# A change to a kernel

A Trainium2 kernel in raw Bass. Each change is traced through the code before it is run; then its result is given, and at the end why.

## The inputs

The reference program's inputs, by name, type and shape:

~~~text
x: float32 [8, 256, 256]
ctx_1024: float32 [8, 120, 256]
g_xattn: float32 [1]
g_ffn: float32 [1]
L0_xattn_w_q: float32 [256, 1024]
L0_xattn_w_kv: float32 [256, 2048]
L0_xattn_w_out: float32 [1024, 256]
L0_xattn_b_out: float32 [256]
L0_ffn_W1: float32 [8, 1024, 256]
L0_ffn_W2: float32 [8, 256, 1024]
L0_ffn_Wr: float32 [8, 256]
~~~

## The kernel

This version passes the check below. Parts that the changes do not touch are left out, as marked.

~~~python
from contextlib import ExitStack
import numpy as np
import concourse.bass as bass
from concourse import mybir
ALU = mybir.AluOpType
ACT = mybir.ActivationFunctionType
AX = mybir.AxisListType
F32 = mybir.dt.float32
F16 = mybir.dt.float16
BF16 = mybir.dt.bfloat16
I32 = mybir.dt.int32
U32 = mybir.dt.uint32
P = 128
B, N, D = 8, 256, 256
M = 120
HEADS, DH = 16, 64
INNER = HEADS * DH
E, DFF = 8, 1024
T = B * N
B_TOKENS = N
KC = D // P
NT = N // P
TT = T // P
PAIRS = HEADS // 2
HP = PAIRS // 2
UNITS = 4
IC = INNER // P
FC = DFF // P
TOPK = 2
TILES = TOPK * T // P + E - 1
# ... lines 31 to 37 stand in the diff
UP_W = 2.0 ** 14
UP_X = 2.0 ** 10
DOWN_Q = 2.0 ** -18
DOWN_KV = 2.0 ** -23
UP_H = 2.0 ** 6
LN_UP_P = float(np.log(4096.0))
EXPONENT = 0x7F800000
HALF_EXPONENT = float(127 << 22)
# ... lines 46 to 65 stand in the diff
SUMS = (1, 3,)
IDENT, CONSTS = 5, 9
BOUNDS = ("Actx", "Awk", "Awq", "A3")
FOUND = ("FE", "FL")
ONCE = {**{name: 0 for name in BOUNDS}, "FE": EARLY_B - 1, "FL": B - 1}
PIECES = (((M, B * M),), ((0, INNER // 2), (INNER // 2, INNER)), ((0, INNER // 2), (INNER // 2, INNER)),
          ((0, INNER // 2), (INNER // 2, INNER)), ((0, D // 2), (D // 2, D)))
class Jobs:
    def __init__(self):
        self.taken = self.positions(PRODUCT_ORDER)
        self.full = self.positions(FULL_ORDER)
        self.high = self.positions(HIGH_ORDER, ("XT", 0))
        self.free = self.positions(FREE_ORDER)
        self.before = {}
# ... lines 80 to 86 left out
    def positions(order, without=None):
        at = {}
        first, last = -max(d for _, d in order), B - min(d for _, d in order)
# ... lines 90 to 102 left out
JOBS = Jobs()
def run_tiles(eng, step):
    for t in range(LISTED, TILES - 1):
        step(t, t % 2, (t + 1) % XG, (t + 1) // XG, False)
    step(TILES - 1, (TILES - 1) % 2, None, None, True)
# ... lines 108 to 114 left out
def build(nc, x, ctxT, wq, wkv, wo, bo, gx, gf, w1, w2, wr, out, xn2_dram, table, w1_dram):
    ctx = ExitStack()
    with ctx:
        def sem(name):
            return ctx.enter_context(nc.semaphore(name))
        def sb(name, shape, dt, scope=ctx):
            return scope.enter_context(nc.sbuf_tensor(name, shape, dt))
# ... lines 122 to 138 left out
        tile_id = sb("tile_id", [P, TILES + 1], F32)
        base = [sb(f"base{i}", [P, E], F32) for i in range(2)]
        onesb = sb("onesb", [P, P], BF16)
        diag = sb("diag", [P, 2, P + 1], BF16)
        amc = sb("amc", [P, 2 * E], F32)
        pw12 = sb("pw12", [P, 2, E], F32)
        upw = [sb(f"upw{i}", [P, 2], F32) for i in range(2)]
        small8 = sb("small8", [P, 12, E], F32)
        small8i = sb("small8i", [P, 2, E], I32)
        blk = [sb(f"blk{i}", [P, 1], I32) for i in range(2)]
        expert_of = sb("expert_of", [P, TILES], I32)
        z_scale = sb("z_scale", [P, TILES], F32)
        h_scale = sb("h_scale", [P, TILES], F32)
        y_scale = sb("y_scale", [P, TILES], F32)
        row_of = sb("row_of", [P, TILES], I32)
        gate_y = sb("gate_y", [P, TILES], F32)
        expert_f = sb("expert_f", [P, TILES], F32)
        add_wait = sb("add_wait", [P, TILES + 1], I32)
        found = sb("found", [P, ENTRY * P], F32)
        by_expert = sb("by_expert", [P, TILES - EARLY, E], F32)
        one_hot = sb("one_hot", [P, TILES - EARLY, E], F32)
        att = ctx.enter_context(ExitStack())
        qT, kT = [None] * 2, [None] * 2
        def heads(i):
            qT[i] = sb(f"qT{i}", [P, 2, PAIRS, N], F16, att)
            kT[i] = sb(f"kT{i}", [P, 2, PAIRS, M], F16, att)
        w1_hi = sb("w1_hi", [P, KC * DFF], F16, att)
        wkvs = sb("wkvs", [P, 2, KC, 2 * INNER], F16, att)
        ctxs = sb("ctxs", [P, 2, KC, B * M], F16, att)
        ln_a = sb("ln_a", [P, 4, TT], F32, att)
        mv = sb("mv", [P, TT, 2], F32, att)
        ln_scale = sb("ln_scale", [P, TT], F32, att)
        ln_shift = sb("ln_shift", [P, TT], F32, att)
        wqs = sb("wqs", [P, 2, KC, INNER], F16, att)
        heads(0)
# ... lines 174 to 197 left out
        ln_b = sb("ln_b", [P, 4, NT], F32, att)
        minus_half = sb("minus_half", [P, TT], F32, att)
        top = sb("top", [P, NT, 8], F32, att)
        chosen = sb("chosen", [P, NT, TOPK, E], F32, att)
        mask = sb("mask", [P, NT, E], F16, att)
        slot_e = sb("slot_e", [P, NT, E], F32, att)
        slot_m = chosen
        slot = [sb(f"slot{i}", [P, NT, TOPK], I32, att) for i in range(2)]
        ratio = sb("ratio", [P, 2, NT], F32, att)
        entry = [sb(f"entry{i}", [P, NT, TOPK, ENTRY], F32, att) for i in range(2)]
        att.close()
        xsT = [sb(f"xsT{i}", [P, 2, KC, P], F16) for i in range(2)]
        yt = [sb(f"yt{i}", [P, D], F32) for i in range(XG)]
        w1_tile = [sb(f"w1_tile{i}", [P, 2, KC, DFF], F16) for i in range(XG)]
        hT = [sb(f"hT{i}", [P, 2, FC, P], F16) for i in range(2)]
        hf = [sb(f"hf{i}", [P, DFF], F32) for i in range(2)]
        xg = [sb(f"xg{i}", [P, D], F32) for i in range(XG)]
        turn_over = sb("turn_over", [P, TILES], F32)
        raw = w2s[:].rearrange("p e s c d -> p (e s c d)").bitcast(F32)
        pad = raw[:, 13824:13824 + ENTRY * P // 2].rearrange("p (r c) -> p r c", c=ENTRY)
        diag5 = raw[:, 14848:14848 + 5 * P // 2].bitcast(BF16).rearrange("p (i n) -> p i n", n=P)
        raw_k, raw_q, raw_v = (raw[:, 2048 * i:2048 * i + 2048].rearrange("p (k n) -> p k n", k=KC) for i in range(3))
        raw_o = raw[:, 6144:8192].rearrange("p (k n) -> p k n", k=IC)
        raw_ctx = raw[:, 8192:8192 + KC * B * M].rearrange("p (k n) -> p k n", k=KC)
        ctx32 = [xn2[i][:, 0:KC * M].rearrange("p (k m) -> p k m", k=KC) for i in range(2)]
        xnT32 = xn2T[:].rearrange("p t k n -> p (t k n)")
        x_rest = [raw[:, 10240 + D * (t - NT):10240 + D * (t - NT + n)].rearrange("p (t d) -> p t d", d=D) for t, n in RESTS]
        def pb(name):
            return ctx.enter_context(nc.psum_tensor(name, [P, 512], F32))
        max_pair = ctx.enter_context(nc.psum_tensor("max_pair", [P, 2, 512], F32))
        max_bank = [max_pair[:, i, :] for i in range(2)]
        st_bank = [pb(f"st_bank{i}") for i in range(2)]
        o_bank = pb("o_bank")
        j_bank = [pb(f"j_bank{i}") for i in range(JOB_BANKS)]
        s_bank, z_bank = max_bank, st_bank
# ... lines 233 to 239 left out
        w_high = [[sem(f"w_high{i}_{j}") for j in range(len(PIECES[i]))] for i in range(5)]
        w_low = [[sem(f"w_low{i}_{j}") for j in range(len(PIECES[i]))] for i in range(5)]
# ... lines 242 to 317 left out
        def half(i, part, lo, hi):
            first = INNER if i == 3 else 0
            return (ctxs, wkvs, wqs, wkvs, wos)[i][:, part, :, first + lo:first + hi]
        block = ctx.enter_context(nc.Block())
        @block.sync
        def _(sp):
# ... lines 324 to 356 left out
            def load_tile(b, t):
                if b != B - 1:
                    return
                if t == 0:
                    sp.wait_ge(experts_done, 1)
                    sp.wait_ge(w1_out, 32 * E)
                    for name in ("Ka", "Kb", "Va", "Vb", "Q0", "Q1", "Q2", "Q3"):
# ... lines 364 to 368 left out
                e = sp.value_load(expert_of[0:1, t:t + 1], min_val=0, max_val=E - 1)
# ... lines 370 to 429 left out
            for t in range(LISTED, TILES):
# ... lines 431 to 433 left out
            for i in range(2):
                sp.wait_ge(y_added[i], 16 * ((TILES + 1 - i) // 2))
        @block.gpsimd
        def _(pool):
            chain = Chain(pool, pool_chain)
            pool.memset(ident[:], 0.0).then_inc(pool_chain, 1)
            pool.memset(onesb[:], 1.0).then_inc(ident_done, 1)
            pool.memset(minus_half[:], -0.5).then_inc(ident_done, 1)
            pool.memset(diag[:, :, P:P + 1], 1e-30).then_inc(ident_done, 1)
            pool.iota(seg[:], [[T, E]], base=0, channel_multiplier=0,
# ... lines 444 to 446 left out
            pool.affine_select(out=ident[:], in_=ident[:], compare_op=ALU.not_equal, fill=1.0, base=0,
# ... lines 448 to 465 left out
                chain.n += 1
                chain.link(pool.tensor_tensor(scale, y, a, ALU.mult))
                pool.tensor_tensor(shift, c, scale, ALU.mult).then_inc(norm_scales, 1)
            def constants(b):
                if b:
                    return
                pool.memset(upper[:], 1.0).then_inc(pool_chain, 1)
                pool.memset(ones[:], 1.0).then_inc(const_done, 1)
                pool.iota(iota8[:], [[1, E]], base=0, channel_multiplier=0,
                          allow_small_or_imprecise_dtypes=True).then_inc(const_done, 1)
                pool.iota(token[:], [[P, TT]], base=0, channel_multiplier=1,
                          allow_small_or_imprecise_dtypes=True).then_inc(const_done, 1)
                pool.iota(row_id[:], [[0, 1]], base=0, channel_multiplier=1,
                          allow_small_or_imprecise_dtypes=True).then_inc(const_done, 1)
                pool.iota(tile_id[:], [[1, TILES + 1]], base=0, channel_multiplier=0,
                          allow_small_or_imprecise_dtypes=True).then_inc(const_done, 1)
                pool.iota(add_wait[:].rearrange("p (k i) -> p k i", i=2), [[16, (TILES + 1) // 2], [0, 2]], base=0,
                          channel_multiplier=0, allow_small_or_imprecise_dtypes=True).then_inc(const_done, 1)
                pool.memset(pad, 0.0).then_inc(pool_chain, 1)
                pool.memset(sel[:], 0.0).then_inc(pool_chain, 1)
                chain.n += 3
                pool.wait_ge(pool_chain, chain.n)
                for h in range(2):
                    ins = pool.iota(pad[64 * h:64 * h + 64, :, 0], [[1, 64]], base=T + 64 * h, channel_multiplier=0,
                                    allow_small_or_imprecise_dtypes=True)
                    if h == 0:
                        chain.link(ins)
                ins.then_inc(const_done, 1)
                pool.wait_ge(const_done, CONSTS - 2)
                pool.affine_select(out=upper[:], in_=upper[:], compare_op=ALU.is_gt, fill=0.0, base=0,
                                   pattern=[[1, P]], channel_multiplier=-1).then_inc(const_done, 1)
                for row in (0, 4, 64, 68):
                    ins = pool.affine_select(out=sel[:], in_=sel[:], compare_op=ALU.not_equal, fill=1.0, base=-row,
                                             pattern=[[-1, HP], [0, M]], channel_multiplier=1)
# ... lines 500 to 543 left out
            def split_low(q, i, k):
                if not 0 <= q < E:
                    return
                pool.wait_ge((w1_high, w2_high)[i][k // 2], q + 1)
                c = 512 * k
                chunk = stage[i][:, c:c + 512]
                chain.link(pool.tensor_scalar(chunk, chunk, upw[q % 2][:, i:i + 1], None, ALU.mult))
                if i == 0:
                    pool.tensor_tensor(w1_lo[:, k], chunk, w1_hi[:, c:c + 512], ALU.subtract).then_inc(w1_low[k], 1)
                else:
                    pool.tensor_tensor(w2_part(q, 1, c), chunk, w2_part(q, 0, c), ALU.subtract).then_inc(w2_low[k], 1)
            def weight_low(b, i, j):
                if b:
                    return
                lo, hi = PIECES[i][j]
                raw = RAWS[i][:, :, lo:hi]
# ... lines 560 to 562 left out
                n = (hi - lo) // WEIGHT_PARTS
                for c in range(0, hi - lo, n):
                    part = raw[:, :, c:c + n]
                    chain.link(pool.tensor_scalar(part, part, up[:, i:i + 1], None, ALU.mult))
                    ins = pool.tensor_tensor(half(i, 1, lo + c, lo + c + n), part, half(i, 0, lo + c, lo + c + n), ALU.subtract)
                    if c + n < hi - lo:
                        chain.link(ins)
                ins.then_inc(w_low[i][j], 1)
            def find_rows(b, late):
                if b != (EARLY_B, B)[late] - 1:
                    return
                n = (EARLY, TILES - EARLY)[late]
# ... lines 575 to 577 left out
                if late:
                    pool.wait_ge(job_full, JOBS.fulled("FE", EARLY_B - 1))
                pool.indirect_dma_start(out=found[0:n, :], out_offset=None, in_=table_b,
                                        in_offset=bass.IndirectOffsetOnAxis(blk[late][0:n, :], 0)).then_inc(found_in, 16)
            def gather(t):
                rows = EARLY_B * N if t < EARLY else T + P
                if t == 0:
                    for name in ("Q0", "Q1", "Q2", "Q3"):
                        pool.wait_ge(job_full, JOBS.fulled(name, B - 1))
                if t in (0, EARLY):
                    pool.wait_ge(rows_done, 1 + (t > 0))
                    for i in range(NT):
                        pool.wait_ge(xn2_out[i], 16 * ((B if t else EARLY_B) + 1))
                if t >= XG:
                    pool.wait_ge(xs_full, t - XG + 1)
                pool.indirect_dma_start(out=xg[t % XG][:], out_offset=None, in_=xn2_dram[0:rows],
                                        in_offset=bass.IndirectOffsetOnAxis(row_of[:, t:t + 1], 0)).then_inc(xg_in[t % XG], 16)
            def add(t):
                rows = EARLY_B * N if t < EARLY else T + P
                if t in (0, EARLY):
                    for i in range(NT):
                        pool.wait_ge(x2_out[i], 16 * ((B if t else EARLY_B) + i))
                most = 16 * ((t + 1) // 2)
                if t in (1, 2):
                    pool.wait_ge(y_added[1 - t % 2], most)
                elif t:
                    if t in (3, EARLY):
                        pool.wait_ge(turns_done, 1 + (t == EARLY))
                    turn = pool.value_load(add_wait[0:1, t + 1:t + 2], min_val=most - 16, max_val=most)
                    pool.wait_ge(y_added[1 - t % 2], turn)
                    pool.tensor_tensor(turn_over[:, t:t + 1], row_id[:], row_id[:], ALU.mult)
                if t >= 2:
                    pool.wait_ge(y_added[t % 2], 16 * (t // 2))
                pool.wait_ge(y_done, t + 1)
                pool.indirect_dma_start(out=out[0:rows], out_offset=bass.IndirectOffsetOnAxis(row_of[:, t:t + 1], 0),
                                        in_=yt[t % XG][:], in_offset=None, compute_op=ALU.add).then_inc(y_added[t % 2], 16)
            def tile_gather(b, t):
                if b == B - 1:
                    gather(t)
            def tile_add(b, t):
                if b == B - 1:
                    add(t)
            for p in range(-8, B + 3):
                p_low(p + 6, 2, 1)
                scatter(p + 4, 1)
                norm2_factors(p + 5)
# ... lines 624 to 631 stand in the diff
                p_low(p + 7, 0, 0)
                tile_add(p + 1, 4)
                find_rows(p + 4, 1)
                tile_gather(p + 6, 3)
                tile_add(p + 4, 3)
                tile_add(p + 1, 5)
                p_low(p + 7, 0, 1)
                tile_gather(p + 7, 0)
                tile_gather(p + 7, 1)
                tile_gather(p + 4, 9)
                tile_add(p + 5, 0)
                constants(p + 8)
                split_low(p + 7 if p else E, 1, 2)
                tile_add(p, 7)
                split_low(p + 7 if p else E, 1, 3)
# ... lines 647 to 664 left out
                split_low(E - 1 if p == 0 else E, 1, 2)
                split_low(E - 1 if p == 0 else E, 1, 3)
# ... lines 667 to 669 left out
            for t in range(LISTED - 1, TILES):
                if t + XG + 1 < TILES:
# ... lines 672 to 674 left out
        def _(act):
# ... lines 676 to 686 left out
            def weight_high(b, i, j):
                if b:
                    return
                lo, hi = PIECES[i][j]
                act.wait_ge(up_done[min(i, 3)], 1 if i < 3 else i - 2)
                nc.scalar.activation(half(i, 0, lo, hi), RAWS[i][:, :, lo:hi], ACT.Copy,
# ... lines 693 to 771 left out
            def norm2(b):
# ... lines 773 to 775 left out
                if b:
                    act.wait_ge(job_full, JOBS.fulled("X2T", b - 1))
# ... lines 778 to 812 left out
            def split_high(q, i, k):
# ... lines 814 to 823 left out
                else:
                    if q < 5:
# ... lines 826 to 828 left out
                        for name in {1: ("Ka", "Kb"), 2: ("Q0", "Q1", "Q2", "Q3"), 3: ("Va", "Vb")}.get(piece, ()):
# ... lines 830 to 959 left out
        def _(dve):
# ... lines 961 to 968 left out
            def constants(b):
# ... lines 970 to 975 left out
                chain.link(nc.vector.tensor_copy(base[0][:], seg[:]))
# ... lines 977 to 1001 left out
            def attn_scales(b, i):
# ... lines 1003 to 1012 left out
                for j in range(i, i + n):
                    if j in SUMS:
                        root = pw[:, j:j + 1]
                        chain.link(nc.vector.tensor_scalar(root.bitcast(I32), root.bitcast(I32), 0.5, HALF_EXPONENT, ALU.mult, ALU.add))
                        chain.link(nc.vector.tensor_scalar(root.bitcast(U32), root.bitcast(U32), EXPONENT, None, ALU.bitwise_and))
                nc.vector.tensor_scalar(up[:, i:i + n].bitcast(I32), pw[:, i:i + n].bitcast(I32), -1.0, UP_W_OVER, ALU.mult,
# ... lines 1019 to 1042 left out
            def weight_low(b, i, j):
                if b:
                    return
                lo, hi = PIECES[i][j]
                dve.wait_ge(w_high[i][j], 1)
                nc.vector.scalar_tensor_tensor(out=half(i, 1, lo, hi), in0=RAWS[i][:, :, lo:hi], scalar=up[:, i:i + 1],
                                               in1=half(i, 0, lo, hi), op0=ALU.mult, op1=ALU.subtract).then_inc(w_low[i][j], 1)
            def all_max(name, b, dst):
                src = j_bank[JOBS.bank(name, b)]
                dve.wait_ge(job_full, JOBS.fulled(name, b))
                nc.vector.tensor_reduce(dst, src[:].rearrange("p (i n) -> p i n", n=P), AX.X, ALU.max).then_inc(job_free, 1)
                dve.wait_ge(job_free, JOBS.freed(name, b))
            def low(dst, src, high, scale, inc):
                if scale == 1.0:
                    ins = nc.vector.tensor_tensor(dst, src, high, ALU.subtract)
                else:
                    ins = nc.vector.scalar_tensor_tensor(out=dst, in0=src, scalar=scale, in1=high,
# ... lines 1060 to 1124 left out
            def norm2_rows(b):
                if not 0 <= b < B:
                    return
                if b:
                    dve.wait_ge(job_full, JOBS.fulled("LG", b - 1))
                src = bank_full("X2T", b)
                nc.vector.tensor_copy(xn2T[:].rearrange("p t k n -> p (t k n)"), src[:]).then_inc(job_free, 1)
            def weight_scales(q):
# ... lines 1133 to 1138 left out
                nc.vector.tensor_scalar(up2.bitcast(I32), power.bitcast(I32), -1.0, UP_W_OVER, ALU.mult, ALU.add).then_inc(upw_done, 1)
            def slots(b):
                if not 0 <= b < B:
                    return
                src = bank_full("RK", b)
                chain.link(nc.vector.tensor_tensor(slot_e[:], src[:, 0:2 * E].rearrange("p (t e) -> p t e", t=NT),
                                                   base[b % 2][:].unsqueeze(1).to_broadcast([P, NT, E]), ALU.add))
                nc.vector.tensor_tensor(base[1 - b % 2][:], src[:, 2 * E:3 * E], base[b % 2][:], ALU.add).then_inc(job_free, 1)
            def choose(b):
                if not 0 <= b < B:
                    return
                src = bank_full("LG", b)
# ... lines 1151 to 1163 left out
                dve.wait_ge(job_free, JOBS.freed("LG", b))
                if b:
                    dve.wait_ge(job_full, JOBS.fulled("RK", b - 1))
# ... lines 1167 to 1184 left out
            def split_low(q, i, k):
                if not 0 <= q < E:
                    return
                dve.wait_ge((w1_high, w2_high)[i][k // 2], q + 1)
                c = 512 * k
                to, high, done = (w1_lo[:, k], w1_hi[:, c:c + 512], w1_low[k]) if i == 0 else \
                    (w2_part(q, 1, c), w2_part(q, 0, c), w2_low[k])
                nc.vector.scalar_tensor_tensor(out=to, in0=stage[i][:, c:c + 512], scalar=upw[q % 2][:, i:i + 1], in1=high,
                                               op0=ALU.mult, op1=ALU.subtract).then_inc(done, 1)
# ... lines 1194 to 1227 left out
            def count_tiles(b, late, stage):
                if b != (EARLY_B, B)[late] - 1:
                    return
                (count_of_each, count_before, place_tiles)[stage](b, late)
            def count_of_each(b, late):
                chain.link(nc.vector.tensor_tensor(cnt, base[(b + 1) % 2][:], seg[:], ALU.subtract))
# ... lines 1234 to 1259 left out
            def part(late):
                return slice(EARLY, TILES) if late else slice(0, EARLY)
            def tile_experts(b, late):
                if b != (EARLY_B, B)[late] - 1:
                    return
                c = part(late)
                n = c.stop - c.start
                chain.link(nc.vector.tensor_tensor(by_expert[:, 0:n], upto.unsqueeze(1).to_broadcast([P, n, E]),
                                                   tile_id[:, 0:n].unsqueeze(2).to_broadcast([P, n, E]), ALU.is_le))
                chain.link(nc.vector.tensor_reduce(expert_f[:, c], by_expert[:, 0:n], AX.X, ALU.add))
                nc.vector.tensor_scalar(expert_of[:, c], expert_f[:, c], float(E - 1), None, ALU.min).then_inc(experts_done, 1)
            def add_turns(b, late):
                if b != B - 1:
                    return
                c = part(late)
                n, lo = c.stop - c.start, max(c.start, 1)
                own = by_expert[:, 0:n, 0]
                dve.wait_ge(const_done, CONSTS)
                chain.link(nc.vector.scalar_tensor_tensor(out=own, in0=expert_f[:, c], scalar=float(E) - 0.5, in1=tile_id[:, c],
                                                          op0=ALU.is_gt, op1=ALU.mult))
                chain.link(nc.vector.tensor_tensor(expert_f[:, c], expert_f[:, c], own, ALU.add))
                own = by_expert[:, 0:c.stop - lo, 0]
                chain.link(nc.vector.tensor_tensor(own, expert_f[:, lo:c.stop], expert_f[:, lo - 1:c.stop - 1], ALU.is_equal))
                nc.vector.scalar_tensor_tensor(out=add_wait[:, lo + 1:c.stop + 1], in0=own, scalar=-16.0, in1=add_wait[:, lo + 1:c.stop + 1],
                                               op0=ALU.mult, op1=ALU.add).then_inc(turns_done, 1)
            def by_tile(vec, dst, n):
                chain.link(nc.vector.tensor_tensor(by_expert[:, 0:n], one_hot[:, 0:n], vec.unsqueeze(1).to_broadcast([P, n, E]),
                                                   ALU.mult))
                chain.link(nc.vector.tensor_reduce(dst, by_expert[:, 0:n], AX.X, ALU.add))
            def tile_scales(b, late, stage):
                if b != B - 1:
                    return
                (expert_scales, up_scales, down_scales)[stage](late)
            def expert_scales(late):
                c, power1, power2 = part(late), pw12[:, 0, :], pw12[:, 1, :]
                n = c.stop - c.start
                dve.wait_ge(experts_done, 1 + late)
                chain.link(nc.vector.tensor_tensor(one_hot[:, 0:n], iota8[:].unsqueeze(1).to_broadcast([P, n, E]),
                                                   expert_of[:, c].unsqueeze(2).to_broadcast([P, n, E]), ALU.is_equal))
                if not late:
                    chain.link(nc.vector.reciprocal(h8, power1))
# ... lines 1301 to 1312 left out
            def row_ids(b, late):
                if b != (EARLY_B, B)[late] - 1:
                    return
                src, c = bank_full(FOUND[late], b), part(late)
                nc.vector.tensor_copy(row_of[:, c], src[:, 0:c.stop - c.start]).then_inc(rows_done, 1)
                nc.vector.tensor_copy(gate_y[:, c], src[:, 64:64 + c.stop - c.start]).then_inc(job_free, 1)
            def tile_gates(b, late):
# ... lines 1320 to 1322 left out
                dve.wait_ge(job_free, JOBS.freed(FOUND[late], (EARLY_B, B)[late] - 1))
# ... lines 1324 to 1350 left out
            for p in range(-3, B + 25):
# ... lines 1352 to 1364 left out
                tile_experts(p - 8, 1)
                norm_o(p, 1, 0)
                tile_h_low(p - 1, 0, 1)
                weight_max(p + 3, 2)
                row_max(p + 1, 1)
                tile_scales(p, 0, 2)
                add_residual(p - 1, 1)
                tile_scales(p - 21, 1, 0)
                tile_h_low(p - 22, 8, 0)
                x_low(p + 2)
                tile_low(p - 21, 8)
                tile_gates(p, 0)
                add_residual(p - 1, 0)
                tile_low(p - 1, 2)
                count_tiles(p - 7, 1, 2)
                tile_h_low(p - 1, 1, 0)
                tile_h_low(p - 1, 1, 1)
# ... lines 1382 to 1394 stand in the diff
                x_stats(p + 2, 1)
                weight_max(p + 3, 0)
                weight_scales(p + 1)
                tile_scales(p - 21, 1, 1)
                weight_low(p + 1, 1, 0)
                weight_low(p + 1, 2, 1)
                count_tiles(p - 6, 1, 0)
                count_tiles(p - 6, 1, 1)
# ... lines 1403 to 1408 stand in the diff
                weight_low(p, 4, 1)
                tile_gated(p - 3, 2)
                split_low(p + 1, 0, 0)
                o_low(p, 1, 0)
                tile_gated(p - 24, 8)
                tile_gated(p - 1, 0)
                attn_scales(p + 3, 2)
                v_low(p + 1, 0)
                tile_h_low(p, 0, 0)
                norm_o(p, 3, 0)
                q_low(p + 2, 0)
                tile_low(p - 1, 3)
                tile_h_low(p - 1, 2, 0)
                split_low(p + 1, 0, 2)
                tile_gated(p - 23, 7)
                q_low(p + 2, 3)
                weight_max(p + 2, 4)
                tile_low(p - 21, 9)
                x_stats(p + 1, 2)
                norm2_rows(p - 1)
                tile_low(p - 9, 7)
                tile_h_low(p - 21, 7, 0)
                weight_low(p, 3, 1)
                tile_gated(p - 21, 6)
                attn_scales(p + 3, 0)
                norm_o(p, 3, 1)
                tile_gated(p - 1, 1)
                q_low(p + 2, 1)
                tile_h_low(p - 11, 6, 1)
# ... lines 1438 to 1445 stand in the diff
                o_low(p, 0, 0)
                tile_h_low(p - 22, 8, 1)
                row_ids(p - 22, 1)
                constants(p + 3)
                norm_o(p + 1, 0, 0)
                split_low(p + 1, 1, 1)
                tile_h_low(p - 1, 2, 1)
                tile_h_low(p - 21, 7, 1)
                tile_h_low(p - 24, 9, 1)
                tile_h_low(p - 7, 5, 1)
                tile_gates(p - 23, 1)
                add_turns(p - 24, 1)
                tile_low(p - 25, 10)
# ... lines 1459 to 1464 stand in the diff
                tile_gated(p - 7, 4)
                tile_low(p - 1, 4)
                add_turns(p - 1, 0)
                weight_low(p + 2, 1, 1)
                k_low(p + 2, 1)
                tile_gated(p - 6, 3)
                tile_scales(p - 22, 1, 2)
                tile_gated(p - 10, 5)
            def step(t, par, buf, before, last):
                if not last:
                    xs_rest(t + 1, 1 - par)
                for a in range(2):
                    h_split(t, a, par)
                y_gated(t - 1, (TILES - 2) % XG if last else (buf - 2) % XG)
            run_tiles(dve, step)
            y_gated(TILES - 1, (TILES - 1) % XG)
        @block.tensor
        def _(pe):
            pe.wait_ge(ident_done, IDENT)
            def three(out, lhs, rhs):
                n = len(lhs)
                for i in range(n):
                    for a, c in ((0, 0), (0, 1), (1, 0)):
                        ins = pe.matmul(out, lhs[i](a), rhs[i](c), start=(i == 0 and a + c == 0),
                                        stop=(i == n - 1 and a == 1))
                return ins
            def plain(out, lhs, rhs):
                for i in range(len(lhs)):
                    ins = pe.matmul(out, lhs[i], rhs[i], start=(i == 0), stop=(i == len(lhs) - 1))
                return ins
            def bank_free(name, b):
                if (name, b) in JOBS.before:
                    pe.wait_ge(job_free, JOBS.freed(*JOBS.before[name, b]))
                return j_bank[JOBS.bank(name, b)]
# ... lines 1499 to 1504 stand in the diff
                dst = bank_free("XT", b)
                pe.wait_ge(xn_done, b + 1)
                for kc in range(KC):
                    for t in range(NT):
                        ins = pe.transpose(dst[:, (kc * NT + t) * P:(kc * NT + t + 1) * P],
                                           xin[:, t, kc * P:(kc + 1) * P], ident[:])
                ins.then_inc(job_full, 1)
            def k_product(b, i):
                if not 0 <= b < B:
                    return
                dst = bank_free("K" + "ab"[i], b)
                if b == 0:
                    pe.wait_ge(ctx32_done, 1)
                    pe.wait_ge(raw_in[1], 16)
# ... lines 1519 to 1521 left out
                for q in range(4):
                    c = 4 * i + q
                    if b == 0:
                        ins = plain(dst[:, q * M:(q + 1) * M], [raw_k[:, kc, c * P:(c + 1) * P] for kc in range(KC)],
                                    [ctx32[0][:, kc, :] for kc in range(KC)])
                        continue
                    ins = three(dst[:, q * M:(q + 1) * M],
# ... lines 1529 to 1531 left out
            def v_product(b, i):
                if not 0 <= b < B:
                    return
                dst = bank_free("V" + "ab"[i], b)
                if b == 0:
                    pe.wait_ge(ctx32_done, 2)
                    pe.wait_ge(raw_in[3], 16)
                    plain(dst[0:M, :], [ctx32[1][:, kc, :] for kc in range(KC)],
# ... lines 1540 to 1545 left out
                three(dst[0:M, :], [lambda a, kc=kc: ctxs[:, a, kc, b * M:b * M + M] for kc in range(KC)],
                      [lambda a, kc=kc: wkvs[:, a, kc, c:c + 512] for kc in range(KC)]).then_inc(job_full, 1)
            def q_product(b, i):
                if not 0 <= b < B:
                    return
                dst = bank_free(f"Q{i}", b)
# ... lines 1552 to 1556 left out
                for q in range(2):
                    c = 2 * i + q
                    if b == 0:
                        ins = plain(dst[:, q * N:(q + 1) * N], [raw_q[:, kc, c * P:(c + 1) * P] for kc in range(KC)],
                                    [xnT32[:, kc * N:(kc + 1) * N] for kc in range(KC)])
                        continue
                    ins = three(dst[:, q * N:(q + 1) * N],
# ... lines 1564 to 1566 left out
            def o_T(b, t, i):
                if not 0 <= b < B:
                    return
                dst = bank_free(f"OT{t}" + "ab"[i], b)
                pe.wait_ge(norm_done, 2 * (UNITS * b + 2 * i + 1) + t + 1)
                for q in range(4):
                    c = (4 * i + q) * P
                    ins = pe.transpose(dst[:, q * P:(q + 1) * P], o[t][:, c:c + P], ident[:])
                ins.then_inc(job_full, 1)
            def max_T(b, hf):
                if not 0 <= b < B:
                    return
                dst = bank_free(f"MT{hf}", b)
                pe.wait_ge(max_read, 4 * b + 2 * hf + 2)
                for t in range(NT):
                    ins = pe.matmul(dst[:, t * P:(t + 1) * P], nmp[hf][:, t, :], identb[:], start=True, stop=True)
                ins.then_inc(job_full, 1)
            def weight_maxima(q):
                if not 0 <= q < E:
                    return
                dst = bank_free("AM", q)
                pe.wait_ge(diag_done, q + 1)
                pe.matmul(dst[:, 0:2 * (P + 1)], onesb[:], diag[:].rearrange("p i n -> p (i n)"), start=True,
                          stop=True).then_inc(job_full, 1)
            def attn_maxima(b, i):
# ... lines 1592 to 1595 left out
                dst, n = bank_free(BOUNDS[i], 0), 1 + (i == 3)
                pe.wait_ge(bound_done[i], n)
                pe.matmul(dst[:, 0:n * P], onesb[:], diag5[:, i:i + n, :].rearrange("p i n -> p (i n)"), start=True,
                          stop=True).then_inc(job_full, 1)
            def out_product(b, t, i):
# ... lines 1601 to 1603 left out
                dst = bank_free(name, b) if i == 0 else j_bank[JOBS.bank(name, b)]
# ... lines 1605 to 1608 left out
                for ic in range(4 * i, 4 * i + 4):
                    for a, c in ((0, 0), (0, 1), (1, 0)):
                        ins = pe.matmul(dst[:, 0:D], oT[t][:, a, ic, :], wos[:, c, ic, :], start=(ic + a + c == 0),
# ... lines 1612 to 1614 left out
            def norm2_T(b):
                if not 0 <= b < B:
                    return
                dst = bank_free("X2T", b)
                pe.wait_ge(xn2_done, 2 * b + 2)
                for t in range(NT):
                    for kc in range(KC):
                        c = (t * KC + kc) * P
                        ins = pe.transpose(dst[:, c:c + P], xn2[t][:, kc * P:(kc + 1) * P], ident[:])
                ins.then_inc(job_full, 1)
            def logits(b):
                if not 0 <= b < B:
                    return
                dst = bank_free("LG", b)
                pe.wait_ge(small_in, 64)
                pe.wait_ge(job_free, JOBS.freed("X2T", b))
                for t in range(NT):
                    for kc in range(KC):
                        ins = pe.matmul(dst[:, t * E:t * E + E], xn2T[:, t, kc, :], wrs[:, kc, :], start=(kc == 0),
                                        stop=(kc == KC - 1))
                ins.then_inc(job_full, 1)
            def ranks(b):
                if not 0 <= b < B:
                    return
                dst = bank_free("RK", b)
                pe.wait_ge(mask_done, b + 1)
                pe.matmul(dst[:, 0:E], upper[:], mask[:, 0, :], start=True, stop=True)
                pe.matmul(dst[:, E:2 * E], ones[:], mask[:, 0, :], start=True, stop=False)
                pe.matmul(dst[:, E:2 * E], upper[:], mask[:, 1, :], start=False, stop=True)
                for t in range(NT):
                    ins = pe.matmul(dst[:, 2 * E:3 * E], ones[:], mask[:, t, :], start=(t == 0), stop=(t == 1))
                ins.then_inc(job_full, 1)
            def row_scores(b, n):
# ... lines 1648 to 1654 left out
                for name in (("Ka", "Q0", "Q1"), ("Kb", "Q2", "Q3"))[hf]:
# ... lines 1656 to 1687 left out
            def values(b, u, t):
                if not 0 <= b < B:
                    return
                g = UNITS * b + u
                for h in range(2):
                    pe.wait_ge(pT_low[h], g + 1)
                pe.wait_ge(job_free, JOBS.freed(("Va", "Vb")[u // 2], b))
                if 2 * g + t:
                    pe.wait_ge(norm_done, 2 * g + t)
                ps = pT[g % 2]
                for h in range(2):
                    for i in range(2):
                        c, head = 2 * h + i, 2 * (2 * u + i) + h
                        n = i * N + t * P
                        ins = three(o_bank[:, c * (DH + 1):(c + 1) * (DH + 1)], [lambda a: ps[:, a, h, n:n + P]],
                                    [lambda a: v[b % 2][:, a, head, :]])
                ins.then_inc(av_full, 1)
            def find_T(b, late):
                if b != (EARLY_B, B)[late] - 1:
                    return
                n = (EARLY, TILES - EARLY)[late]
                dst = bank_free(FOUND[late], b)
                pe.wait_ge(found_in, 16 * (1 + late))
                f = found[0:n, :].rearrange("t (r c) -> t r c", c=ENTRY)
                pe.transpose(dst[:, 0:n], f[:, :, 0], ident[0:n, 0:n])
                pe.transpose(dst[:, 64:64 + n], f[:, :, 1], ident[0:n, 0:n]).then_inc(job_full, 1)
# ... lines 1714 to 1722 left out
            def expert(t):
                return pe.value_load(expert_of[0:1, bass.ds(t, 1)], min_val=0, max_val=E - 1)
# ... lines 1725 to 1750 left out
                    rows_T(t, t % 2, t % XG, t // XG)
            def tile_up(b, t, a):
                if b == B - 1:
                    up_half(t, a, t % 2, t % XG, t // XG)
            def tile_down(b, t):
                if b != B - 1:
                    return
                if t == 0:
                    pe.wait_ge(experts_done, 1)
                    pe.wait_ge(norm_done, 2 * UNITS * B)
                    for k in range(4):
                        pe.wait_ge(w2_low[k], E)
                down_product(expert(t), t, t % 2)
            for p in range(-4, B + 35):
                attn_maxima(p + 4, 2)
                tile_down(p - 1, 1)
                values(p, 3, 0)
                tile_T(p - 1, 5)
                q_product(p + 2, 3)
                norm2_T(p - 1)
                q_product(p + 2, 1)
                tile_up(p - 1, 2, 1)
# ... lines 1773 to 1779 stand in the diff
                tile_T(p - 13, 8)
                tile_up(p - 15, 7, 1)
                col_scores(p + 1, 1)
                max_T(p + 1, 1)
                tile_up(p - 8, 4, 0)
# ... lines 1785 to 1790 stand in the diff
                tile_up(p - 9, 5, 0)
                attn_maxima(p + 2, 3)
                tile_up(p, 1, 1)
                row_scores(p + 2, 0)
                tile_T(p - 15, 9)
                values(p + 1, 0, 1)
                o_T(p, 0, 1)
                q_product(p + 2, 2)
                tile_T(p - 8, 6)
                col_scores(p + 1, 2)
                tile_T(p - 8, 7)
                row_scores(p + 2, 1)
                tile_down(p - 7, 2)
                ranks(p - 1)
                out_product(p, 1, 0)
                values(p + 1, 1, 0)
                tile_up(p - 13, 6, 0)
                out_product(p, 1, 1)
                x_T(p + 3)
                tile_down(p - 35, 8)
                tile_up(p - 13, 6, 1)
                out_product(p, 0, 0)
                tile_T(p - 35, 10)
                tile_T(p, 2)
                out_product(p, 0, 1)
                tile_T(p, 3)
# ... lines 1817 to 1822 stand in the diff
                tile_down(p - 29, 6)
                col_scores(p + 1, 3)
                tile_up(p - 29, 8, 1)
                row_scores(p + 2, 2)
                tile_T(p + 1, 0)
                max_T(p + 2, 0)
                tile_T(p + 1, 1)
                tile_up(p, 2, 0)
                tile_up(p - 27, 8, 0)
                tile_down(p - 8, 3)
# ... lines 1833 to 1838 stand in the diff
                o_T(p + 1, 1, 0)
                tile_down(p - 34, 7)
                v_product(p + 2, 0)
                tile_up(p + 1, 0, 1)
                tile_down(p - 12, 4)
                tile_up(p - 34, 9, 1)
                tile_up(p - 9, 5, 1)
                values(p + 1, 2, 1)
                tile_up(p + 1, 1, 0)
                q_product(p + 3, 0)
                col_scores(p + 2, 0)
            pe.wait_ge(experts_done, 2)
            last_expert = [None]
            def step(t, par, buf, before, last):
# ... lines 1853 to 1860 left out
            down_product(last_expert[0], TILES - 1, (TILES - 1) % 2)
# ... lines 1862 to 1891 left out
~~~

## The check

Each version is built for the chip and then run in the instruction-level simulator with its race detector on. The run must end, and the outputs must be finite and agree with the reference within bounds. A version can fail by a data race, a semaphore race, a deadlock, NaN or inf, wrong values, a read of memory that it has not written, or a refusal by the build. The simulator fills memory that was never written with NaN and refuses most reads of bytes that still belong to an earlier tile. The race detector takes semaphore waits and drains, with what follows from them, as order. Queue order serves between TensorE's matmuls and transposes, except in the row-tile case below; on another engine it does not order a compute instruction's write after an earlier compute instruction's read, whatever the distance. It also counts as data races, when nothing orders them, two engines on one PSUM bank and 32-partition quadrant, reads included; two matmuls from different row tiles of one tiling mode into one bank and quadrant; and two Pool instructions in which different Q7 cores both read or both write the same 16 partitions, the cores being counted from each operand's start partition. A wait on an engine's compute instruction covers its earlier compute instructions. Most reads of SBUF or PSUM bytes last written under another tensor's name are refused, padding included.

## Change 1, to the kernel above

~~~diff
--- before.py
+++ after.py
@@ -31,7 +31,7 @@
 BLOCKS = T // P
 ENTRY = 16
 XG = 4
-EARLY_B = 5
+EARLY_B = 4
 EARLY = (TOPK * EARLY_B * B_TOKENS - E * (P - 1) + P - 1) // P
 LISTED = 10
 EPS = 1e-5
@@ -46,20 +46,20 @@
 UP_W_OVER = float((2 * 127 + 14) << 23)
 RSQRT_MAGIC = float(0x5F3759DF)
 RSQRT_MAGIC_HALF = float(0x5F3759DF - (1 << 22) - (1 << 30))
-PRODUCT_ORDER = (("Awq", 4), ("Q3", 2), ("X2T", -1), ("Q1", 2), ("LG", -1), ("FE", -2), ("Ka", 2), ("Vb", 1), ("OT0a", 0),
-                 ("MT1", 1), ("OT1b", 0), ("Kb", 2), ("A3", 2), ("OT0b", 0), ("Q2", 2), ("RK", -1), ("PJ1", 0),
+PRODUCT_ORDER = (("Awq", 4), ("Q3", 2), ("X2T", -1), ("Q1", 2), ("LG", -1), ("Ka", 2), ("Vb", 1), ("OT0a", 0),
+                 ("MT1", 1), ("OT1b", 0), ("FE", -2), ("Kb", 2), ("A3", 2), ("OT0b", 0), ("Q2", 2), ("RK", -1), ("PJ1", 0),
                  ("FL", -30), ("XT", 3), ("PJ0", 0), ("Actx", 3), ("MT0", 2), ("Awk", 3), ("AM", 2), ("OT1a", 1),
                  ("Va", 2), ("Q0", 3),)
-FULL_ORDER = (("Awq", 4), ("Q3", 2), ("X2T", -1), ("Q1", 2), ("LG", -1), ("FE", -2), ("Ka", 2), ("Vb", 1), ("OT0a", 0),
-              ("MT1", 1), ("OT1b", 0), ("Kb", 2), ("A3", 2), ("OT0b", 0), ("Q2", 2), ("RK", -1), ("FL", -30),
+FULL_ORDER = (("Awq", 4), ("Q3", 2), ("X2T", -1), ("Q1", 2), ("LG", -1), ("Ka", 2), ("Vb", 1), ("OT0a", 0),
+              ("MT1", 1), ("OT1b", 0), ("FE", -2), ("Kb", 2), ("A3", 2), ("OT0b", 0), ("Q2", 2), ("RK", -1), ("FL", -30),
               ("PJ1", 0), ("XT", 3), ("PJ0", 0), ("Actx", 3), ("MT0", 2), ("Awk", 3), ("AM", 2), ("OT1a", 1), ("Va", 2),
               ("Q0", 3),)
 HIGH_ORDER = (("Q3", 1), ("Q1", 1), ("Ka", 1), ("Vb", 0), ("OT0a", -1), ("OT1b", -1), ("OT0b", -1), ("Kb", 1),
               ("Q2", 1), ("XT", 2), ("OT1a", 0), ("Va", 1), ("Q0", 2),)
 FREE_ORDER = (("OT0b", -1), ("RK", -2), ("Q2", 1), ("PJ1", -1), ("XT", 2), ("PJ0", -1), ("Awk", 2), ("MT0", 1),
               ("AM", 1), ("OT1a", 0), ("Awq", 3), ("Va", 1), ("Q0", 2), ("Q3", 2), ("X2T", -1), ("Actx", 3), ("Q1", 2),
-              ("LG", -1), ("FE", -2), ("Ka", 2), ("FL", -22), ("Vb", 1), ("OT0a", 0), ("OT1b", 0), ("A3", 2),
-              ("MT1", 1), ("Kb", 2),)
+              ("LG", -1), ("Ka", 2), ("FL", -22), ("Vb", 1), ("OT0a", 0), ("OT1b", 0), ("A3", 2),
+              ("MT1", 1), ("FE", -2), ("Kb", 2),)
 JOB_BANKS = 3
 WEIGHT_PARTS = 4
 RESTS = ((NT, 4), (NT + 4, TT - NT - 4))
@@ -624,8 +624,8 @@
                 p_low(p + 6, 3, 0)
                 tile_add(p + 4, 2)
                 p_low(p + 6, 3, 1)
+                split_low(p + 7, 0, 1)
                 find_rows(p + 4, 0)
-                split_low(p + 7, 0, 1)
                 tile_gather(p + 6, 2)
                 split_low(p + 7, 0, 3)
                 norm_factors(p + 8, 0)
@@ -1382,13 +1382,10 @@
                 tile_h_low(p - 6, 3, 1)
                 weight_low(p + 1, 2, 0)
                 tile_h_low(p - 7, 5, 0)
-                count_tiles(p - 2, 0, 0)
                 attn_scales(p + 2, 1)
                 tile_h_low(p - 9, 6, 0)
                 norm_o(p, 1, 1)
                 weight_low(p, 3, 0)
-                count_tiles(p - 2, 0, 1)
-                count_tiles(p - 2, 0, 2)
                 first_context(p + 2, 0)
                 max_rows(p + 1, 0)
                 weight_low(p, 4, 0)
@@ -1403,6 +1400,9 @@
                 tile_low(p, 0)
                 score_scale(p + 2)
                 norm_o(p, 2, 0)
+                count_tiles(p - 2, 0, 0)
+                count_tiles(p - 2, 0, 1)
+                count_tiles(p - 2, 0, 2)
                 row_max(p + 1, 2)
                 tile_low(p, 1)
                 norm_o(p, 2, 1)
@@ -1438,8 +1438,6 @@
                 tile_h_low(p - 6, 4, 0)
                 choose(p - 1)
                 row_max(p + 1, 3)
-                row_ids(p - 2, 0)
-                tile_experts(p - 2, 0)
                 k_low(p + 2, 0)
                 tile_h_low(p - 6, 4, 1)
                 v_low(p + 1, 1)
@@ -1459,6 +1457,8 @@
                 o_low(p, 1, 1)
                 attn_scales(p + 2, 3)
                 max_rows(p + 1, 1)
+                row_ids(p - 2, 0)
+                tile_experts(p - 2, 0)
                 split_low(p + 1, 1, 0)
                 row_max(p + 2, 0)
                 norm_o(p + 1, 0, 1)
@@ -1499,6 +1499,12 @@
             def filler(n):
                 for _ in range(n):
                     pe.matmul(o_bank[:, 0:P], onesb[:], onesb[:], start=True, stop=True)
+            def spare(name, b, n):
+                if b != B - 1:
+                    return
+                dst = bank_free(name, b)
+                for _ in range(n):
+                    pe.matmul(dst[:, 0:P], onesb[:], onesb[:], start=True, stop=True)
             def x_T(b):
                 if not 0 <= b < B:
                     return
@@ -1773,7 +1779,6 @@
                 values(p, 3, 1)
                 row_scores(p + 1, 3)
                 logits(p - 1)
-                find_T(p - 2, 0)
                 k_product(p + 2, 0)
                 v_product(p + 1, 1)
                 o_T(p, 0, 0)
@@ -1785,6 +1790,7 @@
                 values(p + 1, 0, 0)
                 tile_up(p - 1, 3, 0)
                 o_T(p, 1, 1)
+                find_T(p - 2, 0)
                 tile_up(p - 1, 3, 1)
                 tile_up(p - 14, 7, 0)
                 k_product(p + 2, 1)
@@ -1817,6 +1823,7 @@
                 tile_down(p, 0)
                 tile_up(p - 8, 4, 1)
                 attn_maxima(p + 3, 0)
+                spare("OT1a", p + 1, 18)
                 values(p + 1, 1, 1)
                 tile_up(p - 30, 9, 0)
                 find_T(p - 30, 1)
@@ -1833,6 +1840,7 @@
                 tile_down(p - 13, 5)
                 attn_maxima(p + 3, 1)
                 tile_T(p, 4)
+                spare("OT1a", p + 1, 44)
                 values(p + 1, 2, 0)
                 weight_maxima(p + 2)
                 tile_up(p + 1, 0, 0)
~~~

### Trace

1. Hunks in order.
 - `EARLY_B` goes from 5 to 4. This alters `EARLY`, `ONCE["FE"]`, `part(late)`, the row limits in `gather`/`add`, the `xn2_out`/`x2_out` counts, and the shapes of `by_expert` and `one_hot`.
 - FE moves after OT1b in `PRODUCT_ORDER` and `FULL_ORDER`, and after MT1 in `FREE_ORDER`. This alters the banks and the `job_full`/`job_free` counts.
 - Pool: `split_low(p + 7, 0, 1)` now precedes `find_rows(p + 4, 0)`.
 - DVE: the three early `count_tiles` move after `norm_o(p, 2, 0)`. `row_ids(p - 2, 0)` and `tile_experts(p - 2, 0)` move after `max_rows(p + 1, 1)`.
 - PE: a new `spare` issues matmuls of `onesb` into a job bank. `find_T(p - 2, 0)` moves after `o_T(p, 1, 1)`. `spare("OT1a", p + 1, 18)` and `spare("OT1a", p + 1, 44)` are added.

2. Numbers from the constant. T = 8·256 = 2048 and TILES = 2·2048/128 + 8 − 1 = 39. Old EARLY = (2560 − 1016 + 127)//128 = 1671//128 = 13. New EARLY = (2048 − 1016 + 127)//128 = 1159//128 = 9. Tiles 0..8 are now early; tiles 9, 10, 11 and 12 change from early to late. `by_expert` and `one_hot` grow from 26·8 to 30·8 floats, 128 bytes each per partition, a small growth. `find_rows` late takes n = 30, and the FL columns 0..29 and 64..93 stay inside 512.

3. Is the FE order consistent on the engines? FE runs for b = 3, so on PE at p = 5. There `find_T` follows `o_T(p, 1, 1)` (OT1b) and precedes `k_product(p + 2, 1)` (Kb), which agrees with the two order lists. On DVE at p = 5, `row_ids` follows `o_low(p, 1, 1)`, `attn_scales(p + 2, 3)` and `max_rows(p + 1, 1)` (MT1), and precedes `k_low(p + 2, 1)` (Kb). That matches `FREE_ORDER`. `job_free` is waited by counts taken from `FREE_ORDER`, the order in which it is incremented, so the reorder itself holds.

4. Do early row ids still come after the counts? DVE at p = 5 runs `count_tiles` 0, 1, 2, then `choose(4)`, `row_ids` and `tile_experts`. The call of `slots` and some other call lines are left out, so whether base is the value after batch 3 at the new place cannot be read. The formula `base[(b + 1) % 2]` reads base[0] for b = 3, which slots(3) writes as `base[1 - 3 % 2]` = base[0]. slots(5), the next writer of base[0], belongs to a later pass, because RK(5) is produced by `ranks(p - 1)` at p = 6. This closes.

5. `spare`: does it write a bank that another job still holds? `b == B - 1` gives p = 6. `bank_free("OT1a", 7)` waits for the previous holder when one is listed. Between the first spare and `o_T(7, 1, 0)` the PE would issue MT0 with b = 8, Awk and AM with q = 8, all outside their ranges, so no other job enters a bank there. The matmuls are PE writes before the PE transposes into the same bank, in queue order, and the PSUM page states that matmuls complete in program order. `onesb` is BF16 [P, P], legal on both sides, and PE waits for `ident_done`. The result is overwritten by four transposes covering 512 columns, before `job_full`. No fault appears here.

6. Pool swap: `split_low(p + 7, 0, 1)` at p = −1 works on q = 6, and `find_rows` for b = 3 is also at p = −1. `split_low` waits `w1_high[0] >= 7`. ACT's place for that split is left out, but it feeds weight splitting rather than `found`. Nothing printed makes a cycle here.

7. Now tile 9, whose class changed. `gather` contains `if t in (0, EARLY): pool.wait_ge(rows_done, 1 + (t > 0))`, so for t = 9 the Pool waits `rows_done >= 2`. Before the change this wait belonged to t = 13. The call is `tile_gather(p + 4, 9)`, made at p = 3, and its place did not move. Where does the second `rows_done` come from? From `row_ids(p - 22, 1)`, on DVE at p = 29. That begins with `bank_full(FOUND[late], b)`, the FL bank, which the PE fills in `find_T(p - 30, 1)`, run when p − 30 = 7, that is p = 37.

8. What does PE issue before p = 37 that needs tile 9? `tile_T(p - 15, 9)` runs at p − 15 = 7, so p = 22. It reaches `rows_T(9, 1, 1, 2)`, which transposes the rows gathered into `xg[1]`. Those rows arrive only with `xg_in[1]`, third increment (16·3 = 48), from gather(9). `tile_up(p - 30, 9, 0)` stands one line before `find_T(p - 30, 1)` in the same pass p = 37, so it also precedes find_T.

 The rows_T body is left out, so its wait is not printed. Its last argument, t // XG = 2, is the round number of the slot, and the PE must be ordered after the gather DMA for the passing version to be free of a race.

9. The cycle:
 - PE at p = 22 stands at tile 9's transposes until gather(9) lands.
 - Pool at p = 3 holds gather(9) until `rows_done` is 2.
 - DVE's second `rows_done` needs FL full.
 - FL full comes from PE at p = 37, behind p = 22 in the same in-order queue.

 No engine can move. Previously tile 9 was early (9 < 13) and needed only `rows_done` 1.

10. Could some other increment satisfy it? `rows_done` is raised in `row_ids` only, in the printed code, and the function returns unless b is 3 (early) or 7 (late). The early call gives one increment, so the count stands at 1. The Pool cannot pass.

11. A second cycle sits on DVE: `tile_low(p - 21, 9)` runs at p = 28, while `row_ids` late runs at p = 29. Tile 9's low half needs tile 9's transposes, which need `rows_done` 2. Even with PE reordered, DVE would stand.

12. Other uses of tile 9: `load_tile` and `expert(9)` read `expert_of[9]`, now written by the late `tile_experts(p - 8, 1)` at DVE p = 15. SP's guard in lines 364 to 368 is left out, so whether a race on those bytes exists cannot be settled. In `add`, the `(3, EARLY)` wait for `turns_done` 2 moves to t = 9. The late `add_turns(p - 24, 1)` is at DVE p = 31, later than the point where DVE would already be stuck.

13. Weighing. The bank reorder, the spare matmuls and the Pool swap close. The constant makes tile 9 late while its gather, transpose and low calls keep places ahead of the late lookup on PE and DVE. That wait cycle is met on every schedule; a race on `expert_of[9]` is only possible and rests on unseen lines. The forecast is a run that stops with PE, Pool and DVE waiting on each other.

Verdict before the run: it deadlocks (chance of passing: 5 in 100).

### Result

The version deadlocked.

~~~text
DeadlockException: Deadlock detected!
simulate(): machine quiescent with 7 timeline(s) still parked — deadlock:
  Core 0: PE waits for PL, PL waits for DVE, DVE waits for ACT, ACT waits for PE.
  Core 0: PE is stuck at I-11674 (EventSemaphore, just before kernel.py:1727): xg_in1 (Sem202) is 32 and must be >= 48. PL I-1592 (DMACopy, kernel.py:593) would add 16, but comes 3 instructions after I-1588, where PL is stuck; 7 more instructions would add to it.
  Core 0: PL is stuck at I-1588 (EventSemaphore, just before kernel.py:593): rows_done (Sem200) is 1 and must be >= 2. DVE I-5555 (TensorCopy, kernel.py:1317) would add 1, but comes 7 instructions after I-5542, where DVE is stuck.
  Core 0: DVE is stuck at I-5542 (TensorScalarPtr, kernel.py:1327): xs_high (Sem206) is 9 and must be >= 10. ACT I-3405 (Activation, kernel.py:846) would add 1, but comes 1 instruction after I-3404, where ACT is stuck; 29 more instructions would add to it.
  Core 0: ACT is stuck at I-3404 (EventSemaphore, just before kernel.py:846): xs_full (Sem205) is 9 and must be >= 10. PE I-11676 (Matmult, kernel.py:1727) would add 1, but comes 2 instructions after I-11674, where PE is stuck; 29 more instructions would add to it.
  Core 0: SP is stuck at I-467 (TensorLoad, kernel.py:369): z_full (Sem208) is 16 and must be >= 18. PE I-11703 (Matmult, kernel.py:1488) would add 1, but comes 27 instructions after I-11674, where PE is stuck; 61 more instructions would add to it.
~~~

## Trying a fix

Steps 9 and 11 found this: `xg_in1` at 32 of 48 stops `rows_T`, `rows_done` at 1 of 2 stops `gather(9)`, and DVE stops in `tile_low` of tile 9 at `xs_high` 9 of 10. Late `find_T` and `row_ids` must precede tile 9's work.

~~~diff
--- before.py
+++ after.py
@@ -1424,4 +1424,5 @@
                 q_low(p + 2, 3)
                 weight_max(p + 2, 4)
+                row_ids(p - 21, 1)
                 tile_low(p - 21, 9)
                 x_stats(p + 1, 2)
@@ -1444,5 +1445,4 @@
                 o_low(p, 0, 0)
                 tile_h_low(p - 22, 8, 1)
-                row_ids(p - 22, 1)
                 constants(p + 3)
                 norm_o(p + 1, 0, 0)
@@ -1799,4 +1799,5 @@
                 tile_up(p, 1, 1)
                 row_scores(p + 2, 0)
+                find_T(p - 15, 1)
                 tile_T(p - 15, 9)
                 values(p + 1, 0, 1)
@@ -1827,5 +1828,4 @@
                 values(p + 1, 1, 1)
                 tile_up(p - 30, 9, 0)
-                find_T(p - 30, 1)
                 tile_down(p - 29, 6)
                 col_scores(p + 1, 3)
~~~

Pool has passed the late `find_rows` when it reaches `gather(9)`, so `find_T` can run at PE pass 22 and `row_ids` at DVE pass 28, each just before its engine's stop. FL stays the last job in all its orders, so banks and counts hold. Left-out guards for tile 9's late scales and expert could still hide a second wait or race; most likely they follow `EARLY`. Chance of passing: 72 in 100.

The patched version passed the check.

The run confirms that the patch cures the fault with `EARLY_B = 4` kept; the patched version was not run on a chip. It drops no work: on PE and DVE the calls between the new and the old place of the late lookup now come after it. The forecast's guards for late scales and expert are a guess at left-out lines; the pass does not show them. FL's -30 and -22 no longer match its calls and could become -15 and -21.

## Why change 1 failed

The deciding rule is the code's waits in queue order: an engine held at a wait never issues the later instruction on which that wait depends. In the passing kernel the same wait stood at `gather(13)`, since tiles 9 to 12 were early. A chip would hang too (not run): the Trainium skill's hang-debugging page names unsatisfiable semaphore waits as a cause of hangs.

The trace in hindsight. The forecast was right. Steps 7 to 9 decided it, with step 11, which comes nearest to the reported cycle by naming DVE's `tile_low(p - 21, 9)` at p = 28; no step names ACT as the fourth link (step 6 mentions ACT only for the weight split).

Step 5 is false in a detail: "Awk and AM with q = 8". At p = 6 `weight_maxima(p + 2)` gets 8, but `attn_maxima(p + 3, 1)` gets 9; both are out of range, so its conclusion stands.

Step 8 inferred the `rows_T` wait from left-out lines, and the message confirms it. For step 12's possible race on `expert_of`, the patched version keeps tile 9 late and passed, so the check found none there; the guard itself stays unseen.

To carry over. When a constant moves the boundary between early and late items, recompute which items change side, and check on every engine that none of their hand-placed calls that wait, directly or through other engines, for the late side's increment stands before an instruction of that engine on which the increment depends.
